# A change to a kernel

A Trainium2 kernel in raw Bass. Each change is traced through the code before it is run; then its result is given, and at the end why.

## The inputs

The reference program's inputs, by name, type and shape:

~~~text
x: float32 [4, 256, 128]
ctx_1024: float32 [4, 512, 128]
L0_attn_Wq: float32 [128, 128]
L0_attn_bq: float32 [128]
L0_attn_Wk: float32 [128, 128]
L0_attn_bk: float32 [128]
L0_attn_Wv: float32 [128, 128]
L0_attn_bv: float32 [128]
L0_attn_Wo: float32 [128, 128]
L0_attn_bo: float32 [128]
L0_xattn_Wq: float32 [128, 128]
L0_xattn_bq: float32 [128]
L0_xattn_Wk: float32 [128, 128]
L0_xattn_bk: float32 [128]
L0_xattn_Wv: float32 [128, 128]
L0_xattn_bv: float32 [128]
L0_ffn_Wr: float32 [8, 128]
L0_ffn_br: float32 [8]
L0_ffn_W1: float32 [8, 512, 128]
L0_ffn_b1: float32 [8, 512]
L0_ffn_W2: float32 [8, 128, 512]
L0_ffn_b2: float32 [8, 128]
~~~

## The kernel

This version passes the check below. Parts that the changes do not touch are left out, as marked.

~~~python
from contextlib import ExitStack
import concourse.bass as bass
from concourse import mybir
F32 = mybir.dt.float32
BF16 = mybir.dt.bfloat16
I32 = mybir.dt.int32
U32 = mybir.dt.uint32
ALU = mybir.AluOpType
ACT = mybir.ActivationFunctionType
AX = mybir.AxisListType
P = 128
B, S, D = 4, 256, 128
NT = S // P
TILES = B * NT
H = 16
DK = D // H
SK = 512
KT = SK // P
E, FF = 8, 512
FC = FF // P
PARTS = 3
PAIRS = PARTS * PARTS * DK
VW = 32
EPS = 1e-5
DECAY = 0.25
REGION = B * S + P
ROWS = E * REGION + P
LATE = S // P + 1
XW = D + 4
NOBODY = 1 << 20
FT = (B * S - E) // P + E
FT_OFTEN = FT - 2
EBITS, EWORD = 3, 8
RBITS, RWORD = 7, 3
FTE = -(-FT // EWORD) * EWORD
FTR = -(-FT // RWORD) * RWORD
FTP = max(FTE, FTR)
assert E <= 1 << EBITS and ROWS // P <= 1 << RBITS
WBUF = 6
ZBUF = 4
ONES2 = 0x3F803F80
TCOLS = S + 2 * E
SHUT = -1e30
CEIL = 1e30
UNITS = [(0, 0, 4), (0, 4, 4), (1, 0, 8), (0, 8, 4), (0, 12, 4), (1, 8, 8)]
NU = len(UNITS)
KBUF = 3
EBUF = 7
START = [("proj", 0, 0), ("proj", 1, 0), ("rouse", 0, 8), ("max", 0, 0), ("max", 0, 1), ("max", 0, 2),
         ("max", 0, 3), ("shift", 0, 0), ("max", 0, 4), ("max", 0, 5), ("shift", 0, 1)]
ROUND = [("pv", -1, 2), ("max", 1, 0), ("pv", -1, 3), ("evac", -1, 0), ("max", 1, 1), ("x2t", -2, 0),
         ("max", 1, 2), ("turn", -1, 0), ("exp", 0, 0), ("exp", 0, 1), ("back", -1, 0), ("out", -1, 0),
         ("exp", 0, 2), ("norm1", -1, 0), ("proj", 2, 0), ("route", -2, 0), ("exp", 0, 3), ("exp", 0, 4),
         ("x1t", -1, 0), ("exp", 0, 5), ("max", 1, 3), ("q2", -1, 0), ("pv", 0, 0), ("relu", -1, 0),
         ("pv", 0, 1), ("rank", -2, 0), ("shift", 1, 0), ("max", 1, 4), ("max", 1, 5), ("cross", -1, 0),
         ("ctx", 0, 0), ("shift", 1, 1), ("norm2", -1, 0)]
CHAIN = [("pv", -1, 2), ("pv", -1, 3), ("evac", -1, 0), ("turn", -1, 0), ("back", -1, 0), ("out", -1, 0),
         ("x2t", -2, 0), ("warm", -1, 8), ("norm1", -1, 0), ("route", -2, 0), ("x1t", -1, 0),
         ("warm", -1, 2), ("q2", -1, 0), ("rank", -2, 0), ("warm", -1, 1), ("relu", -1, 0), ("cross", -1, 0),
         ("warm", -1, 6), ("norm2", -1, 0), ("x2t", -1, 0), ("warm", -1, 2), ("route", -1, 0),
         ("rank", -1, 0), ("warm", -1, 18)]
def schedule():
    out = list(START)
    for r in range(B):
        out += [(kind, r + rel, u) for kind, rel, u in ROUND if 0 <= r + rel < B and (r > 0 or rel >= 0)]
    return out + [(kind, B + rel, u) for kind, rel, u in CHAIN]
def expert_schedule(first, past):
    out = [("gather", first, 0)]
    for i in range(first, past + 1):
        out += [("gather", i + 1, 0), ("up", i, 0), ("down", i - 1, 0)]
    return [p for p in out if first <= p[1] < past]
USES = {"proj": "mmm", "ctx": "mm", "max": "s", "shift": "m", "exp": "s", "back": "m", "out": "m",
        "x1t": "m", "q2": "m", "relu": "s", "cross": "m", "x2t": "m", "route": "m", "rank": "m",
        "gather": "m", "up": "s", "down": "m"}
def slots(order):
    at = {"s": 0, "m": 0}
    out = {}
    for piece in order:
        for j, ring in enumerate(USES.get(piece[0], "")):
            out[(*piece, j)] = (at[ring] % 2, at[ring] // 2)
            at[ring] += 1
    return out
def decoder_kernel(nc, xtok, xT, ctxT, wts, cols, rows, w1T, w2T, b1c, b2r, tables, out):
    order = schedule()
    spans = [(0, FT_OFTEN), (FT_OFTEN, FT)]
    place = slots(order + expert_schedule(*spans[0]) + expert_schedule(*spans[1]))
    norm_at = {p: n + 1 for n, p in enumerate(q for q in order if q[0] in ("out", "cross"))}
    norms = len(norm_at)
    WQ, WK, WV, WO, XQ, XK, XV, WR = range(8)
    BQ, BK, XBQ, XBK, BV = range(5)
    BO, XBV, BR = range(3)
    parts_dram = nc.dram_tensor("parts_dram", [B, 2, PARTS, DK, H, S], BF16, kind="Internal").ap()
    sorted_dram = nc.dram_tensor("sorted_dram", [ROWS, XW], F32, kind="Internal").ap()
    with ExitStack() as ctx:
        def sb(name, shape, dt=F32):
            return ctx.enter_context(nc.sbuf_tensor(name, shape, dt))
        def psum(name, cols_):
            return ctx.enter_context(nc.psum_tensor(name, [P, cols_], F32))
        def sem(name):
            return ctx.enter_context(nc.semaphore(name))
        w_sb = sb("w_sb", [P, 7 * D + E])
        cols_sb = sb("cols_sb", [P, 5])
        rows_sb = sb("rows_sb", [P, 2 * D + E])
        xT_sb = sb("xT_sb", [P, B * S])
        x_sb = sb("x_sb", [P, TILES, D])
        ctxT_sb = sb("ctxT_sb", [P, B * SK])
# ... lines 107 to 110 left out
        def W(i):
            return w_sb[:, i * D:(i + 1) * D] if i < WR else w_sb[:, WR * D:WR * D + E]
        def R(i):
            return rows_sb[:, i * D:(i + 1) * D] if i < BR else rows_sb[:, BR * D:BR * D + E]
        ident = sb("ident", [P, P])
        identb = sb("identb", [P, P], BF16)
        maskb = sb("maskb", [P, 4, P], BF16)
        before = sb("before", [P, P], BF16)
        onesb = sb("onesb", [P, P], BF16)
        blank = sb("blank", [P, XW])
        mhalf = sb("mhalf", [P, NT])
        ones = sb("ones", [2, S], BF16)
        decay = tab_sb[:, 0:S]
        rank8 = tab_sb[:, S:S + E]
        region = tab_sb[:, S + E:S + 2 * E]
        fills = tab_sb[0:1, S + 2 * E:S + 3 * E]
        lower = tab_sb[0:1, S + 3 * E:S + 3 * E + E * E].rearrange("p (a b) -> p a b", a=E)
        number = tab_sb[0:1, S + 3 * E + E * E:S + 3 * E + E * E + FTP * E].rearrange("p (i e) -> p i e", e=E)
        eplace = tab_sb[0:1, NTAB - 2 * FTP:NTAB - FTP]
        rplace = tab_sb[0:1, NTAB - FTP:NTAB]
        rest = sb("rest", [P, 2, S])
        parts = sb("parts", [P, 2, 2, PARTS, S], BF16)
        qx = sb("qx", [P, B, H, S], BF16)
        kx = sb("kx", [P, B, H, S], BF16)
        vx = sb("vx", [P, KBUF, NT, H, VW])
        mx = sb("mx", [P, 2, H, NT])
# ... lines 137 to 185 left out
        xres = [room[:, at + k * D:at + (k + 1) * D] for k in range(2)]
        token_room = qx[:, :, :, :].rearrange("p b h t -> p (b h t)").bitcast(F32)
        xt = [token_room[:, i * XW:(i + 1) * XW] for i in range(FT)]
        yo = [token_room[:, FT * XW + i * D:FT * XW + (i + 1) * D] for i in range(FT)]
# ... lines 190 to 195 left out
        ps_m = [psum(f"ps_m{i}", 512) for i in range(2)]
        ps_o = psum("ps_o", 1024)
        s_full = [sem(f"s_full{i}") for i in range(2)]
        s_free = [sem(f"s_free{i}") for i in range(2)]
        m_full = [sem(f"m_full{i}") for i in range(2)]
        m_free = [sem(f"m_free{i}") for i in range(2)]
        ring = {"s": (ps_s, s_full, s_free), "m": (ps_m, m_full, m_free)}
        ld_w = sem("ld_w")
        ld_rows = sem("ld_rows")
        ld_qk = sem("ld_qk")
        ld_x0 = sem("ld_x0")
        ld_cols = sem("ld_cols")
        ld_wv = sem("ld_wv")
        ld_xT = sem("ld_xT")
        ld_x = sem("ld_x")
        ld_ctx = [sem(f"ld_ctx{i}") for i in range(2)]
        ld_ffn = sem("ld_ffn")
        stored = [[sem(f"stored{b}_{w}") for w in range(2)] for b in range(B)]
        spread = [[sem(f"spread{b}_{half}") for half in range(2 if b == 0 else 1)] for b in range(B)]
        shifted = [[sem(f"shifted{b}_{u}") for u in range(2)] for b in range(B)]
        pool_done = sem("pool_done")
        consts = sem("consts")
        ones_ready = sem("ones_ready")
        ones_rows = sem("ones_rows")
        residual_ready = sem("residual_ready")
        dve = sem("dve")
        var_ready = sem("var_ready")
        rstd_ready = sem("rstd_ready")
        vx_ready = sem("vx_ready")
        first_part = sem("first_part")
        parts_ready = sem("parts_ready")
        mhi_ready = sem("mhi_ready")
# ... lines 228 to 250 left out
        def filled(eng, name, piece, j=0):
            slot, n = place[(*piece, j)]
            eng.wait_ge(ring[name][1][slot], n + 1)
            return ring[name][0][slot], ring[name][2][slot]
        def taken(eng, name, piece, j=0):
            slot, n = place[(*piece, j)]
            eng.wait_ge(ring[name][2][slot], n + 1)
        def vacant(pe, name, piece, j=0):
            slot, n = place[(*piece, j)]
            if n:
                pe.wait_ge(ring[name][2][slot], n)
            return ring[name][0][slot], ring[name][1][slot]
        def word_values(eng, words, k, bits, per_word, top):
            word = eng.value_load(words[0:1, k:k + 1], min_val=0, max_val=(1 << bits * per_word) - 1)
            return [((word >> bits * i) & ((1 << bits) - 1)).with_bounds(min_val=0, max_val=top)
                    for i in range(per_word)]
        def tile_experts(eng):
            return [e for k in range(FTE // EWORD) for e in word_values(eng, eword32, k, EBITS, EWORD, E - 1)]
        def tile_count(eng):
            return eng.value_load(ntiles32[0:1, 0:1], min_val=0, max_val=FT)
        @block.sync
        def _(sp):
            sp.dma_start(w_sb[:, 0:2 * D], wts[:, 0:2 * D]).then_inc(ld_qk, 16)
            sp.dma_start(w_sb[:, 2 * D:3 * D], wts[:, 2 * D:3 * D]).then_inc(ld_wv, 16)
            sp.dma_start(xT_sb[:, S:2 * S], xT[:, S:2 * S]).then_inc(ld_xT, 16)
            sp.wait_ge(ones_ready, 1)
            sp.dma_start(kx[PAIRS:PAIRS + 2, :, :, :].rearrange("o b h t -> o (b h) t"),
                         ones[:, :].unsqueeze(1).to_broadcast([2, B * H, S])).then_inc(ones_rows, 16)
            span = B * SK // 2
            for piece in order:
                kind, b, u = piece
                if kind == "proj":
                    def store(w, i):
                        sp.dma_start(parts_dram[b, w, i].rearrange("d h t -> h d t"), parts[:, b % 2, w, i, :])\
                            .then_inc(stored[b][w], 16)
                    for w in range(2):
                        sp.wait_ge(first_part, 2 * b + w + 1)
                        store(w, 0)
                    for w in range(2):
                        for i in range(1, PARTS):
                            sp.wait_ge(parts_ready, 4 * b + 2 * w + i)
                            store(w, i)
                    for part in range(2 if b == 0 else 1):
                        n = H // 2 if b == 0 else H
                        heads = slice(part * n, (part + 1) * n)
                        q_rows, k_rows = [parts_dram[b, w, :, :, heads, :].rearrange("i d h t -> i d (h t)") for w in range(2)]
                        sp.wait_ge(stored[b][0], 16 * PARTS)
                        for c in range(PARTS):
                            sp.dma_start(qx[c * PARTS * DK:(c + 1) * PARTS * DK, b, heads, :],
                                         q_rows[c].unsqueeze(0).to_broadcast([PARTS, DK, n * S])).then_inc(spread[b][part], 16)
                        sp.wait_ge(stored[b][1], 16 * PARTS)
                        sp.dma_start(kx[0:PAIRS, b, heads, :], k_rows.rearrange("i d n -> (i d) n").unsqueeze(0)
                                     .to_broadcast([PARTS, PARTS * DK, n * S])).then_inc(spread[b][part], 16)
                    if b == 0:
                        sp.dma_start(tab_sb[:, 0:TCOLS], tables[:, 0:TCOLS]).then_inc(ld_tab, 16)
                        sp.dma_start(tab_sb[0:1, TCOLS:], tables[0:1, TCOLS:]).then_inc(ld_tab, 16)
                        sp.dma_start(xT_sb[:, 2 * S:], xT[:, 2 * S:]).then_inc(ld_xT, 16)
                    if b == 1:
                        sp.dma_start(w_sb[:, 3 * D:], wts[:, 3 * D:]).then_inc(ld_w, 16)
                        sp.dma_start(ctxT_sb[:, 0:span], ctxT[:, 0:span]).then_inc(ld_ctx[0], 16)
                        sp.dma_start(x_sb[:, :, :], xtok.rearrange("(n p) d -> p n d", p=P)).then_inc(ld_x, 16)
                    if b == 2:
                        sp.dma_start(b1_sb[:, :], b1c).then_inc(ld_ffn, 16)
                        sp.wait_ge(blank_ready, 1)
                        sp.dma_start(sorted_dram[E * REGION:, :], blank[:, :]).then_inc(blanked, 16)
                        sp.dma_start(ctxT_sb[:, span:], ctxT[:, span:]).then_inc(ld_ctx[1], 16)
                        sp.dma_start(b2_sb[:, :, :].rearrange("p e d -> p (e d)"), b2r.partition_broadcast(P))\
                            .then_inc(ld_b2, 16)
                if kind == "max" and 0 <= NU * (b - 1) + u < E:
                    e = NU * (b - 1) + u
                    filled(sp, "s", piece)
                    sp.dma_start(w2_sb[:, e, :, :].rearrange("p c d -> p (c d)"), w2T[:, e * FC * D:(e + 1) * FC * D])\
                        .then_inc(ld_ffn, 16)
                if kind == "rank" and b == B - 2:
                    sp.wait_ge(ends_ready, 1)
                    for e in range(E):
                        row = sp.value_load(end32[0:1, e:e + 1], min_val=0, max_val=(E - 1) * REGION + (B - 1) * S)
                        sp.dma_start(sorted_dram[bass.ds(row, LATE * P), :].rearrange("(n p) w -> p n w", p=P),
                                     blank[:, :].unsqueeze(1).to_broadcast([P, LATE, XW])).then_inc(blanked, 16)
                if kind == "shift":
                    taken(sp, "m", piece)
                    heads = slice(u * H // 2, (u + 1) * H // 2)
                    for i in range(2):
                        sp.dma_start(qx[PAIRS + i:PAIRS + i + 1, b, heads, :].rearrange("o h (t q) -> o (h t) q", t=NT),
                                     mshift[:, b % 2, u, i, :]).then_inc(shifted[b][u], 16)
            sp.wait_ge(table_ready, 1)
            experts, blocks = [], []
            def load_w1(i):
                if i == len(experts):
                    experts.extend(word_values(sp, eword32, i // EWORD, EBITS, EWORD, E - 1))
                if i >= WBUF:
                    filled(sp, "s", ("up", i - WBUF, 0))
                sp.dma_start(w1_t[i % WBUF].rearrange("p (a f) -> p a f", a=1),
                             w1T.rearrange("p (e f) -> p e f", e=E)[:, bass.ds(experts[i], 1), :])\
                             .then_inc(w1_full[i % WBUF], 16)
            def load_tokens(i):
                if i == len(blocks):
                    blocks.extend(word_values(sp, rword32, i // RWORD, RBITS, RWORD, E * REGION // P))
                if i == 0:
                    sp.wait_ge(placed, 16 * TILES)
                sp.dma_start(xt[i], sorted_dram[bass.ds(blocks[i] * P, P), :]).then_inc(xt_full[i], 16)
            for i in range(2):
                load_w1(i)
            sp.wait_ge(table_ready, 2)
            for i in range(FT_OFTEN):
                load_tokens(i)
                if i + 2 < FT_OFTEN:
                    load_w1(i + 2)
            with sp.If(tile_count(sp) > FT_OFTEN):
                for i in range(FT_OFTEN, FT):
                    load_w1(i)
                    load_tokens(i)
        @block.gpsimd
        def _(pool):
            pool.dma_start(cols_sb[:, :], cols).then_inc(ld_cols, 16)
            signals = {}
            def own(ins, signal=pool_done):
                signals[signal.name] = signals.get(signal.name, 0) + 1
                ins.then_inc(signal, 1)
                pool.wait_ge(signal, signals[signal.name])
            own(pool.memset(ident[:, :], 0.0))
            own(pool.memset(maskb[:, :, :], 0.0))
            own(pool.affine_select(out=ident[:, :], in_=ident[:, :], compare_op=ALU.not_equal, fill=1.0, base=0,
                                   pattern=[[-1, P]], channel_multiplier=1))
            own(pool.affine_select(out=maskb[:, :, :], in_=maskb[:, :, :], compare_op=ALU.is_ge, fill=SHUT, base=0,
                                   pattern=[[0, 4], [-1, P]], channel_multiplier=1))
            own(pool.tensor_copy(identb[:, :], ident[:, :]), consts)
            pool.dma_start(rows_sb[:, :], rows.partition_broadcast(P)).then_inc(ld_rows, 16)
            own(pool.memset(blank[:, :], 0.0))
            own(pool.memset(blank[:, D:D + 1].bitcast(I32), NOBODY), blank_ready)
            own(pool.memset(mhalf[:, :], -0.5))
            own(pool.memset(x2[:, :, D:XW], 0.0))
            own(pool.iota(x2[:, :, D].bitcast(I32), pattern=[[P, TILES]], base=0, channel_multiplier=1))
            own(pool.memset(onesb[:, :], 1.0))
            own(pool.affine_select(out=before[:, :], in_=onesb[:, :], compare_op=ALU.is_gt, fill=0.0, base=0,
                                   pattern=[[1, P]], channel_multiplier=-1))
            pool.wait_ge(ld_tab, 32)
            own(pool.tensor_copy(regionb[:, :], region[0:1, :]), consts)
            pool.wait_ge(ld_x, 16)
            pool.wait_ge(ld_rows, 16)
            own(pool.tensor_tensor(x_sb[:, :, :], x_sb[:, :, :],
                                   R(BO).unsqueeze(1).to_broadcast([P, TILES, D]), ALU.add), residual_ready)
            for kind, b, u in order:
                if kind in ("out", "cross"):
                    pool.wait_ge(var_ready, norm_at[(kind, b, u)])
                    k = 0 if kind == "out" else 1
                    own(pool.tensor_tensor(rstd[:, k, :], var[:, k, :], mhalf[:, 0:NT], ALU.pow), rstd_ready)
                if kind == "rank":
                    if b == B - 1:
                        pool.wait_ge(blanked, 16 * (E + 1))
                    pool.wait_ge(ranked, b + 1)
                    for n in range(b * NT, (b + 1) * NT):
                        pool.indirect_dma_start(out=sorted_dram, out_offset=bass.IndirectOffsetOnAxis(ap=slot32[:, n:n + 1], axis=0),
                                                in_=x2[:, n, :], in_offset=None).then_inc(placed, 16)
            def write_tile(i):
                pool.wait_ge(yo_ready, i + 1)
                pool.indirect_dma_start(out=out, out_offset=bass.IndirectOffsetOnAxis(
                    ap=xt[i][:, D:D + 1].bitcast(I32), axis=0), in_=yo[i], in_offset=None,
                    bounds_check=B * S - 1, oob_is_err=False).then_inc(done, 16)
            def write_tiles(first, past):
                for i in range(first, past):
                    write_tile(i)
                pool.wait_ge(done, 16 * past)
            pool.wait_ge(table_ready, 1)
            count = tile_count(pool)
            write_tiles(*spans[0])
            with pool.If(count > FT_OFTEN):
                write_tiles(*spans[1])
        @block.scalar
        def _(act):
            act.dma_start(xT_sb[:, 0:S], xT[:, 0:S]).then_inc(ld_x0, 16)
            act.wait_ge(ld_cols, 16)
            for piece in order:
                kind, b, u = piece
                if kind == "proj":
                    if b >= 2:
                        for w in range(2):
                            act.wait_ge(stored[b - 2][w], 16 * PARTS)
                    for w in range(2):
                        y, _f = filled(act, "m", piece, w)
                        act.activation(parts[:, b % 2, w, 0, :], y[:, 0:S], ACT.Identity,
                                       bias=cols_sb[:, BQ + w:BQ + w + 1]).then_inc(first_part, 1)
                    vp, free = filled(act, "m", piece, 2)
                    act.wait_ge(vx_ready, 1)
                    if b >= KBUF:
                        act.wait_ge(pv_done, 4 * (b - KBUF + 1))
                    act.activation(vx[:, b % KBUF, :, :, 0:DK].rearrange("p t h d -> p (t h) d"),
                                   vp[:, 0:NT * D].rearrange("p (t h d) -> p (t h) d", t=NT, h=H), ACT.Copy)\
                                   .then_inc(free, 1)
                if kind == "ctx":
                    k2, free = filled(act, "m", piece, 0)
                    if b >= KBUF:
                        filled(act, "s", ("relu", b - KBUF, 0))
                    act.activation(k2T[:, b % KBUF, :], k2[:, :], ACT.Identity, bias=cols_sb[:, XBK:XBK + 1])\
                        .then_inc(free, 1)
                if kind == "shift":
# ... lines 447 to 450 left out
                if kind == "exp":
                    sc, free = filled(act, "s", piece)
                    k = NU * b + u
                    if k >= EBUF:
                        ob, ou = divmod(k - EBUF, NU)
                        act.wait_ge(pv_done, 4 * ob + (2 if ou < 3 else 4))
                    act.activation(es[:, k % EBUF, :], sc[:, :], ACT.Exp, scale=float(DK) ** -0.5).then_inc(free, 1)
                if kind == "evac":
                    act.wait_ge(pv_done, 4 * b + 4)
# ... lines 460 to 464 left out
                if kind == "back":
                    at, free = filled(act, "m", piece)
                    act.activation(attnT[:, :], at[:, 0:S], ACT.Identity, bias=cols_sb[:, BV:BV + 1]).then_inc(free, 1)
                if kind == "x1t":
                    at, free = filled(act, "m", piece)
                    act.activation(x1T[:, :], at[:, 0:S], ACT.Copy).then_inc(free, 1)
                if kind == "q2":
                    at, free = filled(act, "m", piece)
                    act.activation(q2T[:, :], at[:, 0:S], ACT.Identity, bias=cols_sb[:, XBQ:XBQ + 1]).then_inc(free, 1)
                if kind == "relu":
                    at, free = filled(act, "s", piece)
# ... lines 476 to 484 left out
            def deviation(i):
                act.wait_ge(vart_ready, i + 1)
                act.activation(devt[:, i % ZBUF:i % ZBUF + 1], vart[:, i % ZBUF:i % ZBUF + 1], ACT.Sqrt)\
                    .then_inc(devt_ready, 1)
            def tiles(first, past):
                for piece in expert_schedule(first, past):
                    kind, i, _u = piece
                    if kind == "gather" and i - 3 >= first:
                        deviation(i - 3)
                    if kind == "gather":
# ... lines 495 to 498 left out
                    if kind == "up":
# ... lines 500 to 502 left out
                        for c in range(FC):
                            ins = act.activation(hT[i % 2][:, c * P:(c + 1) * P], at[:, c * P:(c + 1) * P], ACT.Relu,
                                                 bias=b1_sb[:, bass.ds(experts[i] * FC + c, 1)])
                        ins.then_inc(free, 1)
                for i in range(past - 3, past):
                    if i >= first:
                        deviation(i)
            tiles(*spans[0])
            with act.If(count > FT_OFTEN):
                tiles(*spans[1])
        @block.tensor
        def _(pe):
            pe.wait_ge(ld_x0, 16)
            pe.wait_ge(ld_qk, 16)
            def keep_warm(times):
                for _i in range(times):
                    pe.matmul(ps_o[:, 0:512], identb[:, :], maskb[:, :, :], start=True, stop=True)
            for piece in order:
                kind, b, u = piece
                if kind == "proj":
                    if b:
                        pe.wait_ge(ld_xT, 16 if b == 1 else 32)
                    xTb = xT_sb[:, b * S:(b + 1) * S]
                    for w in (WQ, WK):
                        y, full = vacant(pe, "m", piece, w)
                        pe.matmul(y[:, 0:S], W(w), xTb, start=True, stop=True).then_inc(full, 1)
                    if b == 0:
                        pe.wait_ge(ld_wv, 16)
                    v, full = vacant(pe, "m", piece, 2)
                    for t in range(NT):
                        mm = pe.matmul(v[:, t * D:(t + 1) * D], xTb[:, t * P:(t + 1) * P], W(WV), start=True, stop=True)
                    mm.then_inc(full, 1)
                if kind == "ctx":
                    pe.wait_ge(ld_ctx[2 * b // B], 16)
                    pe.wait_ge(ld_w, 16)
                    cT = ctxT_sb[:, b * SK:(b + 1) * SK]
                    k2, full = vacant(pe, "m", piece, 0)
                    pe.matmul(k2[:, :], W(XK), cT, start=True, stop=True).then_inc(full, 1)
                    v, full = vacant(pe, "m", piece, 1)
                    for t in range(KT):
                        mm = pe.matmul(v[:, t * D:(t + 1) * D], cT[:, t * P:(t + 1) * P], W(XV), start=True, stop=True)
                    mm.then_inc(full, 1)
                if kind == "rouse":
                    pe.wait_ge(consts, 1)
                    keep_warm(u)
                if kind == "max":
                    if u == 0 or b == 0 and u == NU // 2:
                        pe.wait_ge(spread[b][u // (NU // 2) if b == 0 else 0], 16 * (PARTS + 1))
                    sc, full = vacant(pe, "s", piece)
                    t, h0, _n = max_unit(u)
                    keys = (t + 1) * P
                    hs = 512 // keys
                    for bank in range(2):
                        o = sc[:, bank * 512:(bank + 1) * 512].rearrange("p (h k) -> p h k", h=hs)
                        pe.matmul(o[:, :, t * P:keys], identb[:, :], maskb[:, 0:hs, :], start=True, stop=False,
                                  skip_group_check=True)
                        for j in range(hs):
                            h = h0 + bank * hs + j
                            mm = pe.matmul(o[:, j, :], qx[0:PAIRS, b, h, t * P:(t + 1) * P], kx[0:PAIRS, b, h, 0:keys],
                                           start=False, stop=(j == hs - 1), skip_group_check=True)
                    mm.then_inc(full, 1)
                if kind == "warm":
                    pe.wait_ge(attn_ready, B)
                    keep_warm(u)
                if kind == "shift":
                    for last in (NU // 2 * (u + 1) - 2, NU // 2 * (u + 1) - 1):
                        taken(pe, "s", ("max", b, last))
                    mt, full = vacant(pe, "m", piece)
                    pe.transpose(mt[0:H, 0:P], mx[:, b % 2, u * H // 2:(u + 1) * H // 2, :].rearrange("p h t -> p (h t)"),
                                 ident[:, :]).then_inc(full, 1)
                if kind == "exp":
                    if u % (NU // 2) == 0:
                        pe.wait_ge(shifted[b][u // (NU // 2)], 32)
                        if b == 0 and u == 0:
                            pe.wait_ge(ones_rows, 16)
                    sc, full = vacant(pe, "s", piece)
                    kt, h0, n = UNITS[u]
                    qs = S - kt * P
                    for j in range(n):
                        h = h0 + j
                        mm = pe.matmul(sc[:, j * qs:(j + 1) * qs], kx[0:PAIRS + 2, b, h, kt * P:(kt + 1) * P],
                                       qx[0:PAIRS + 2, b, h, kt * P:S], start=True, stop=True)
                    mm.then_inc(full, 1)
                if kind == "pv":
                    pe.wait_ge(p_ready, NU * b + (3 if u < 2 else 6))
                    if u == 0:
                        taken(pe, "m", ("proj", b, 0), 2)
                        if b:
                            pe.wait_ge(attn_ready, b)
                    for kt in range(NT):
                        for j in range(4):
# ... lines 594 to 596 left out
                            mm = pe.matmul(ps_o[VW * j:VW * (j + 1), u * S + kt * P:(u + 1) * S], vx[:, b % KBUF, kt, h, :],
                                           es[:, (NU * b + k) % EBUF, at:at + qs], start=(kt == 0), stop=(kt == 1))
                    mm.then_inc(pv_done, 1)
                if kind == "turn":
# ... lines 601 to 612 left out
                if kind == "out":
                    taken(pe, "m", ("back", b, 0))
                    y, full = vacant(pe, "m", piece)
                    for t in range(NT):
                        mm = pe.matmul(y[:, t * D:(t + 1) * D], attnT[:, t * P:(t + 1) * P], W(WO), start=True, stop=True)
                    mm.then_inc(full, 1)
                if kind == "x1t":
# ... lines 620 to 624 left out
                if kind == "q2":
                    taken(pe, "m", ("x1t", b, 0))
                    at, full = vacant(pe, "m", piece)
                    pe.matmul(at[:, 0:S], W(XQ), x1T[:, :], start=True, stop=True).then_inc(full, 1)
                if kind == "relu":
                    taken(pe, "m", ("q2", b, 0))
                    taken(pe, "m", ("ctx", b, 0))
                    at, full = vacant(pe, "s", piece)
                    for k in range(KT):
                        mm = pe.matmul(at[:, k * S:(k + 1) * S], k2T[:, b % KBUF, k * P:(k + 1) * P], q2T[:, :],
                                       start=True, stop=True)
                    mm.then_inc(full, 1)
                if kind == "cross":
# ... lines 638 to 651 left out
                if kind == "route":
                    taken(pe, "m", ("x2t", b, 0))
                    at, full = vacant(pe, "m", piece)
                    for t in range(NT):
                        mm = pe.matmul(at[:, t * E:(t + 1) * E], x2T[:, t * P:(t + 1) * P], W(WR),
                                       start=True, stop=True)
                    mm.then_inc(full, 1)
                if kind == "rank":
# ... lines 660 to 663 left out
                    for t in range(NT + 1):
                        n = b * NT + t
                        o = at[:, t * E:(t + 1) * E]
                        if t < NT:
                            pe.matmul(o, onesb[0:1, :], regionb[0:1, :], start=True, stop=False)
                            pe.matmul(o, before[:, :], hotb[:, n, :], start=False, stop=(n == 0))
                        for m in range(n):
                            mm = pe.matmul(o, onesb[:, :], hotb[:, m, :], start=(m == 0 and t == NT), stop=(m == n - 1))
                    mm.then_inc(full, 1)
            pe.wait_ge(ld_ffn, 16 * (E + 1))
# ... lines 674 to 677 left out
            def tiles(first, past):
                for piece in expert_schedule(first, past):
# ... lines 680 to 684 left out
                    if kind == "up":
# ... lines 686 to 688 left out
                        for c in range(FC):
                            mm = pe.matmul(at[:, c * P:(c + 1) * P], w1_t[i % WBUF][:, c * P:(c + 1) * P], xsT[i % 2],
                                           start=True, stop=True)
                        mm.then_inc(full, 1)
                    if kind == "down":
# ... lines 694 to 704 left out
        def _(v):
            link = [0]
            def mark(ins):
                link[0] += 1
                ins.then_inc(dve, 1)
                return link[0]
            def own(ins):
                v.wait_ge(dve, mark(ins))
            def variance(k):
                for t in range(NT):
                    ins = v.bn_stats(stats[:, t, :], z[k][:, t, :])
                own(ins)
                for t in range(NT):
                    ins = v.bn_aggr(mv[:, k, t, :], stats[:, t, :])
                own(ins)
                v.tensor_scalar(var[:, k, :], mv[:, k, :, 1], EPS, None, ALU.add).then_inc(var_ready, 1)
            def normalise(k, dst, ready):
                for t in range(NT):
                    ins = v.tensor_scalar(dst[:, t, :], z[k][:, t, :], mv[:, k, t, 0:1], rstd[:, k, t:t + 1],
                                          ALU.subtract, ALU.mult)
                ins.then_inc(ready, 1)
            v.memset(ones[:, :].bitcast(U32), ONES2).then_inc(ones_ready, 1)
            v.memset(vx[:, :, :, :, :].rearrange("p b t h w -> p (b t h) w")[:, :, DK + 1:VW], 0.0)
            v.memset(vx[:, :, :, :, :].rearrange("p b t h w -> p (b t h) w")[:, :, DK:DK + 1], 1.0)\
                .then_inc(vx_ready, 1)
            for piece in order:
                kind, b, u = piece
                if kind == "proj":
                    if b == 0:
                        v.wait_ge(ld_cols, 16)
                    if b >= 2:
                        for w in range(2):
                            v.wait_ge(stored[b - 2][w], 16 * PARTS)
                    for w in range(2):
                        p = [parts[:, b % 2, w, i, :] for i in range(PARTS)]
                        y, free = filled(v, "m", piece, w)
                        v.wait_ge(first_part, 2 * b + w + 1)
                        v.scalar_tensor_tensor(out=rest[:, w, :], in0=y[:, 0:S], scalar=cols_sb[:, BQ + w:BQ + w + 1],
                                               in1=p[0], op0=ALU.add, op1=ALU.subtract).then_inc(free, 1)
                        taken(v, "m", piece, w)
                        v.tensor_copy(p[1], rest[:, w, :]).then_inc(parts_ready, 1)
                        v.wait_ge(parts_ready, 4 * b + 2 * w + 1)
                        v.tensor_tensor(p[2], rest[:, w, :], p[1], ALU.subtract).then_inc(parts_ready, 1)
                if kind == "ctx":
                    vp, free = filled(v, "m", piece, 1)
                    v.wait_ge(ld_rows, 16)
                    if b >= KBUF:
                        filled(v, "m", ("cross", b - KBUF, 0))
                    v.tensor_tensor(v2[:, b % KBUF, :, :], vp[:, :].rearrange("p (k d) -> p k d", k=KT),
                                    R(XBV).unsqueeze(1).to_broadcast([P, KT, D]), ALU.add).then_inc(free, 1)
                if kind == "max":
                    sc, free = filled(v, "s", piece)
                    t, h0, n = max_unit(u)
                    if u == 0 and b >= 2:
                        filled(v, "m", ("shift", b - 2, 1))
                    v.tensor_reduce(mx[:, b % 2, h0:h0 + n, t], sc[:, :].rearrange("p (h k) -> p h k", h=n), AX.X,
# ... lines 761 to 767 left out
                if kind == "exp":
# ... lines 769 to 771 left out
                    qs = S - kt * P
                    e = es[:, (NU * b + u) % EBUF, :].rearrange("p (h q) -> p h q", h=nh)
                    v.scalar_tensor_tensor(out=e, in0=e, scalar=CEIL, in1=decay[:, 0:qs].unsqueeze(1).to_broadcast([P, nh, qs]),
                                           op0=ALU.min, op1=ALU.mult).then_inc(p_ready, 1)
                if kind == "turn":
# ... lines 777 to 780 left out
                    for t in range(NT):
                        ins = v.reciprocal(rden[:, t, :], o[:, t, :, DK])
                    own(ins)
                    for t in range(NT):
                        ins = v.tensor_tensor(attn[:, t, :].rearrange("p (h d) -> p h d", h=H), o[:, t, :, 0:DK],
                                              rden[:, t, :].unsqueeze(2).to_broadcast([P, H, DK]), ALU.mult)
                        if t == 0:
                            own(ins)
# ... lines 789 to 815 left out
                if kind == "route":
# ... lines 817 to 819 left out
                    v.tensor_tensor(lg[:, :, :], at[:, 0:NT * E].rearrange("p (t e) -> p t e", t=NT),
                                    R(BR).unsqueeze(1).to_broadcast([P, NT, E]), ALU.add).then_inc(free, 1)
                    taken(v, "m", piece)
                    own(v.tensor_reduce(lgmax[:, :], lg[:, :, :], AX.X, ALU.max))
# ... lines 824 to 828 left out
                    v.tensor_tensor(hotb[:, b * NT:(b + 1) * NT, :], hot[:, :, :],
                                    lgmax[:, :].unsqueeze(2).to_broadcast([P, NT, E]), ALU.is_equal)\
                                    .then_inc(hot_ready, 1)
                if kind == "rank":
# ... lines 833 to 841 left out
            taken(v, "m", ("rank", B - 1, 0))
            own(v.tensor_tensor(more[:, :, :], total[:, :].unsqueeze(2).to_broadcast([1, E, E]),
                                fills.unsqueeze(1).to_broadcast([1, E, E]), ALU.is_gt))
            own(v.tensor_reduce(ntile[:, :], more[:, :, :], AX.X, ALU.add))
            own(v.tensor_tensor(more[:, :, :], lower, ntile[:, :].unsqueeze(1).to_broadcast([1, E, E]), ALU.mult))
            own(v.tensor_reduce(ends[:, :], more[:, :, :], AX.X, ALU.add))
            own(v.tensor_tensor(past[:, :, :], ends[:, :].unsqueeze(1).to_broadcast([1, FTP, E]), number, ALU.is_le))
            own(v.tensor_reduce(texp[:, :], past[:, :, :], AX.X, ALU.add))
            own(v.tensor_tensor(past2[:, :, :], past[:, :, :], ntile[:, :].unsqueeze(1).to_broadcast([1, FTP, E]), ALU.mult))
            own(v.tensor_reduce(tfirst[:, :], past2[:, :, :], AX.X, ALU.add))
            own(v.scalar_tensor_tensor(out=past[:, :, 0], in0=texp[:, :], scalar=E - 1.0, in1=eplace,
# ... lines 853 to 866 left out
            def residual(i):
                v.wait_ge(xt_full[i], 16)
                return v.tensor_tensor(xres[i % 2], xt[i][:, 0:D],
                                       b2_sb[:, bass.ds(experts[i], 1), :].rearrange("p a d -> p (a d)"), ALU.add)
            def normalise_tile(i):
                k = i % ZBUF
                v.wait_ge(devt_ready, i + 1)
                own(v.reciprocal(rstdt[:, k:k + 1], devt[:, k:k + 1]))
                v.tensor_scalar(yo[i], zt[k], mvt[:, k, 0:1], rstdt[:, k:k + 1], ALU.subtract, ALU.mult)\
                    .then_inc(yo_ready, 1)
# ... lines 877 to 898 left out
NTAB = S + 3 * E + E * E + FTP * E + 2 * FTP
def shape_tables(np):
    late = np.arange(S)[None, :] - np.arange(P)[:, None]
    decay = np.where(late >= 0, np.maximum(late, 1).astype(np.float64) ** -DECAY, 0.0)
    e = np.arange(E)
    flat = [E - e, REGION * e, P * e, (e[None, :] <= e[:, None]).ravel(), np.repeat(np.arange(FTP), E),
            1 << EBITS * (np.arange(FTP) % EWORD), 1 << RBITS * (np.arange(FTP) % RWORD)]
    flat = np.concatenate(flat)
    return np.concatenate([decay, np.broadcast_to(flat, (P, flat.size))], axis=1).astype(np.float32)
def max_unit(u):
    half, k = divmod(u, NU // 2)
    return (0, 8 * half, 8) if k == 0 else (1, 8 * half + 4 * (k - 1), 4)
def where(kt, h):
    for k, (t, h0, n) in enumerate(UNITS):
        if t == kt and h0 <= h < h0 + n:
            return k, (h - h0) * (S - kt * P)
def kernel(**inputs):
# ... lines 916 to 935 left out
    for name, v in arrays.items():
        arrays[name] = np.ascontiguousarray(v)
        args.append(nc.dram_tensor(name, v.shape, mybir.dt.from_np(v.dtype), kind="ExternalInput").ap())
    args.append(nc.dram_tensor("out", (B * S, D), F32, kind="ExternalOutput").ap())
# ... lines 940 to 943 left out
~~~

## The check

Each version is built for the chip and then run in the instruction-level simulator with its race detector on. The run must end, and the outputs must be finite and agree with the reference within bounds. A version can fail by a data race, a semaphore race, a deadlock, NaN or inf, wrong values, a read of memory that it has not written, or a refusal by the build. The simulator fills memory that was never written with NaN and refuses most reads of bytes that still belong to an earlier tile.

## Change 1, to the kernel above

~~~diff
--- before.py
+++ after.py
@@ -45,6 +45,7 @@
 UNITS = [(0, 0, 4), (0, 4, 4), (1, 0, 8), (0, 8, 4), (0, 12, 4), (1, 8, 8)]
 NU = len(UNITS)
 KBUF = 3
+SPREADS = 2 * PARTS * PARTS
 EBUF = 7
 START = [("proj", 0, 0), ("proj", 1, 0), ("rouse", 0, 8), ("max", 0, 0), ("max", 0, 1), ("max", 0, 2),
          ("max", 0, 3), ("shift", 0, 0), ("max", 0, 4), ("max", 0, 5), ("shift", 0, 1)]
@@ -89,7 +90,6 @@
     WQ, WK, WV, WO, XQ, XK, XV, WR = range(8)
     BQ, BK, XBQ, XBK, BV = range(5)
     BO, XBV, BR = range(3)
-    parts_dram = nc.dram_tensor("parts_dram", [B, 2, PARTS, DK, H, S], BF16, kind="Internal").ap()
     sorted_dram = nc.dram_tensor("sorted_dram", [ROWS, XW], F32, kind="Internal").ap()
     with ExitStack() as ctx:
         def sb(name, shape, dt=F32):
@@ -120,6 +120,8 @@
         blank = sb("blank", [P, XW])
         mhalf = sb("mhalf", [P, NT])
         ones = sb("ones", [2, S], BF16)
+        w_turned = sb("w_turned", [P, 2, D])
+        qkb_sb = sb("qkb_sb", [P, 2])
         decay = tab_sb[:, 0:S]
         rank8 = tab_sb[:, S:S + E]
         region = tab_sb[:, S + E:S + 2 * E]
@@ -205,13 +207,14 @@
         ld_qk = sem("ld_qk")
         ld_x0 = sem("ld_x0")
         ld_cols = sem("ld_cols")
+        ld_qkb = sem("ld_qkb")
+        w_ready = sem("w_ready")
         ld_wv = sem("ld_wv")
-        ld_xT = sem("ld_xT")
+        ld_xT = [sem(f"ld_xT{i}") for i in range(2)]
         ld_x = sem("ld_x")
         ld_ctx = [sem(f"ld_ctx{i}") for i in range(2)]
         ld_ffn = sem("ld_ffn")
-        stored = [[sem(f"stored{b}_{w}") for w in range(2)] for b in range(B)]
-        spread = [[sem(f"spread{b}_{half}") for half in range(2 if b == 0 else 1)] for b in range(B)]
+        spread = [sem(f"spread{b}") for b in range(B)]
         shifted = [[sem(f"shifted{b}_{u}") for u in range(2)] for b in range(B)]
         pool_done = sem("pool_done")
         consts = sem("consts")
@@ -272,7 +275,7 @@
         def _(sp):
             sp.dma_start(w_sb[:, 0:2 * D], wts[:, 0:2 * D]).then_inc(ld_qk, 16)
             sp.dma_start(w_sb[:, 2 * D:3 * D], wts[:, 2 * D:3 * D]).then_inc(ld_wv, 16)
-            sp.dma_start(xT_sb[:, S:2 * S], xT[:, S:2 * S]).then_inc(ld_xT, 16)
+            sp.dma_start(xT_sb[:, S:2 * S], xT[:, S:2 * S]).then_inc(ld_xT[0], 16)
             sp.wait_ge(ones_ready, 1)
             sp.dma_start(kx[PAIRS:PAIRS + 2, :, :, :].rearrange("o b h t -> o (b h) t"),
                          ones[:, :].unsqueeze(1).to_broadcast([2, B * H, S])).then_inc(ones_rows, 16)
@@ -280,31 +283,21 @@
             for piece in order:
                 kind, b, u = piece
                 if kind == "proj":
-                    def store(w, i):
-                        sp.dma_start(parts_dram[b, w, i].rearrange("d h t -> h d t"), parts[:, b % 2, w, i, :])\
-                            .then_inc(stored[b][w], 16)
+                    def spread_part(w, i):
+                        for k in range(PARTS):
+                            row = (PARTS * i + k if w == 0 else PARTS * k + i) * DK
+                            sp.dma_start((qx, kx)[w][row:row + DK, b, :, :], parts[:, b % 2, w, i, :]).then_inc(spread[b], 16)
                     for w in range(2):
                         sp.wait_ge(first_part, 2 * b + w + 1)
-                        store(w, 0)
+                        spread_part(w, 0)
                     for w in range(2):
                         for i in range(1, PARTS):
                             sp.wait_ge(parts_ready, 4 * b + 2 * w + i)
-                            store(w, i)
-                    for part in range(2 if b == 0 else 1):
-                        n = H // 2 if b == 0 else H
-                        heads = slice(part * n, (part + 1) * n)
-                        q_rows, k_rows = [parts_dram[b, w, :, :, heads, :].rearrange("i d h t -> i d (h t)") for w in range(2)]
-                        sp.wait_ge(stored[b][0], 16 * PARTS)
-                        for c in range(PARTS):
-                            sp.dma_start(qx[c * PARTS * DK:(c + 1) * PARTS * DK, b, heads, :],
-                                         q_rows[c].unsqueeze(0).to_broadcast([PARTS, DK, n * S])).then_inc(spread[b][part], 16)
-                        sp.wait_ge(stored[b][1], 16 * PARTS)
-                        sp.dma_start(kx[0:PAIRS, b, heads, :], k_rows.rearrange("i d n -> (i d) n").unsqueeze(0)
-                                     .to_broadcast([PARTS, PARTS * DK, n * S])).then_inc(spread[b][part], 16)
+                            spread_part(w, i)
                     if b == 0:
                         sp.dma_start(tab_sb[:, 0:TCOLS], tables[:, 0:TCOLS]).then_inc(ld_tab, 16)
                         sp.dma_start(tab_sb[0:1, TCOLS:], tables[0:1, TCOLS:]).then_inc(ld_tab, 16)
-                        sp.dma_start(xT_sb[:, 2 * S:], xT[:, 2 * S:]).then_inc(ld_xT, 16)
+                        sp.dma_start(xT_sb[:, 2 * S:], xT[:, 2 * S:]).then_inc(ld_xT[1], 16)
                     if b == 1:
                         sp.dma_start(w_sb[:, 3 * D:], wts[:, 3 * D:]).then_inc(ld_w, 16)
                         sp.dma_start(ctxT_sb[:, 0:span], ctxT[:, 0:span]).then_inc(ld_ctx[0], 16)
@@ -362,6 +355,7 @@
                     load_tokens(i)
         @block.gpsimd
         def _(pool):
+            pool.dma_start(qkb_sb[:, :], cols[:, BQ:BK + 1].rearrange("(h d) k -> d h k", d=DK)).then_inc(ld_qkb, 16)
             pool.dma_start(cols_sb[:, :], cols).then_inc(ld_cols, 16)
             signals = {}
             def own(ins, signal=pool_done):
@@ -419,17 +413,17 @@
         @block.scalar
         def _(act):
             act.dma_start(xT_sb[:, 0:S], xT[:, 0:S]).then_inc(ld_x0, 16)
+            act.wait_ge(ld_qkb, 16)
             act.wait_ge(ld_cols, 16)
             for piece in order:
                 kind, b, u = piece
                 if kind == "proj":
                     if b >= 2:
-                        for w in range(2):
-                            act.wait_ge(stored[b - 2][w], 16 * PARTS)
+                        act.wait_ge(spread[b - 2], 16 * SPREADS)
                     for w in range(2):
                         y, _f = filled(act, "m", piece, w)
                         act.activation(parts[:, b % 2, w, 0, :], y[:, 0:S], ACT.Identity,
-                                       bias=cols_sb[:, BQ + w:BQ + w + 1]).then_inc(first_part, 1)
+                                       bias=qkb_sb[:, w:w + 1]).then_inc(first_part, 1)
                     vp, free = filled(act, "m", piece, 2)
                     act.wait_ge(vx_ready, 1)
                     if b >= KBUF:
@@ -513,7 +507,7 @@
         @block.tensor
         def _(pe):
             pe.wait_ge(ld_x0, 16)
-            pe.wait_ge(ld_qk, 16)
+            pe.wait_ge(w_ready, 1)
             def keep_warm(times):
                 for _i in range(times):
                     pe.matmul(ps_o[:, 0:512], identb[:, :], maskb[:, :, :], start=True, stop=True)
@@ -521,11 +515,11 @@
                 kind, b, u = piece
                 if kind == "proj":
                     if b:
-                        pe.wait_ge(ld_xT, 16 if b == 1 else 32)
+                        pe.wait_ge(ld_xT[b // 2], 16)
                     xTb = xT_sb[:, b * S:(b + 1) * S]
                     for w in (WQ, WK):
                         y, full = vacant(pe, "m", piece, w)
-                        pe.matmul(y[:, 0:S], W(w), xTb, start=True, stop=True).then_inc(full, 1)
+                        pe.matmul(y[:, 0:S], w_turned[:, w, :], xTb, start=True, stop=True).then_inc(full, 1)
                     if b == 0:
                         pe.wait_ge(ld_wv, 16)
                     v, full = vacant(pe, "m", piece, 2)
@@ -546,8 +540,8 @@
                     pe.wait_ge(consts, 1)
                     keep_warm(u)
                 if kind == "max":
-                    if u == 0 or b == 0 and u == NU // 2:
-                        pe.wait_ge(spread[b][u // (NU // 2) if b == 0 else 0], 16 * (PARTS + 1))
+                    if u == 0:
+                        pe.wait_ge(spread[b], 16 * SPREADS)
                     sc, full = vacant(pe, "s", piece)
                     t, h0, _n = max_unit(u)
                     keys = (t + 1) * P
@@ -727,19 +721,21 @@
             v.memset(vx[:, :, :, :, :].rearrange("p b t h w -> p (b t h) w")[:, :, DK + 1:VW], 0.0)
             v.memset(vx[:, :, :, :, :].rearrange("p b t h w -> p (b t h) w")[:, :, DK:DK + 1], 1.0)\
                 .then_inc(vx_ready, 1)
+            v.wait_ge(ld_qk, 16)
+            v.tensor_copy(w_turned[:, :, :].rearrange("p w (d h) -> p w d h", d=DK),
+                          w_sb[:, 0:2 * D].rearrange("p (w h d) -> p w d h", w=2, d=DK)).then_inc(w_ready, 1)
             for piece in order:
                 kind, b, u = piece
                 if kind == "proj":
                     if b == 0:
-                        v.wait_ge(ld_cols, 16)
+                        v.wait_ge(ld_qkb, 16)
                     if b >= 2:
-                        for w in range(2):
-                            v.wait_ge(stored[b - 2][w], 16 * PARTS)
+                        v.wait_ge(spread[b - 2], 16 * SPREADS)
                     for w in range(2):
                         p = [parts[:, b % 2, w, i, :] for i in range(PARTS)]
                         y, free = filled(v, "m", piece, w)
                         v.wait_ge(first_part, 2 * b + w + 1)
-                        v.scalar_tensor_tensor(out=rest[:, w, :], in0=y[:, 0:S], scalar=cols_sb[:, BQ + w:BQ + w + 1],
+                        v.scalar_tensor_tensor(out=rest[:, w, :], in0=y[:, 0:S], scalar=qkb_sb[:, w:w + 1],
                                                in1=p[0], op0=ALU.add, op1=ALU.subtract).then_inc(free, 1)
                         taken(v, "m", piece, w)
                         v.tensor_copy(p[1], rest[:, w, :]).then_inc(parts_ready, 1)
~~~

### Trace

1. Hunks in order.
- `SPREADS = 2 * PARTS * PARTS` = 18. `parts_dram` is dropped.
- New SBUF tensors are `w_turned` [128, 2, 128] fp32 and `qkb_sb` [128, 2] fp32.
- Semaphores: `ld_qkb` and `w_ready` are added, `ld_xT` becomes a pair, `stored` is removed, and `spread` is one per batch.
- SP: the DRAM round trip is replaced by `spread_part`, with direct SBUF to SBUF DMAs into `qx` and `kx`. The xT loads go to `ld_xT[0]` and `ld_xT[1]`.
- Pool: a DMA of permuted biases goes into `qkb_sb`.
- ScalarE: waits on `ld_qkb` and on `spread[b - 2]`, with the bias from `qkb_sb`.
- PE: waits on `w_ready`, `ld_xT[b // 2]` and `spread[b]`, with the stationary operand from `w_turned`.
- VectorE: a copy into `w_turned`, waits on `ld_qkb` and `spread[b - 2]`, and the scalar from `qkb_sb`.

2. Weight permutation. The copy writes `w_turned` viewed as `p w (d h) -> p w d h` with d=8, so h=16. It reads `w_sb[:, 0:2 * D]` as `p (w h d) -> p w d h`, w=2, d=8, h=16. Both views are [128, 2, 8, 16]. Output column d*16+h of w takes input column h*8+d. For d=3, h=5, column 53 takes column 43. The matmul then puts head 5, component 3 on PSUM partition 53. Each operand has the partition dim plus three free dims, fp32 in SBUF on both sides, and each start is element aligned. That fits the four-dim operand layout.

3. Bias permutation. Do the biases follow the same order? `cols[:, BQ:BK + 1].rearrange("(h d) k -> d h k", d=DK)` is [8, 16, 2], 256 elements, and `qkb_sb` is [128, 2], also 256. Flat order gives row d*16+h = cols row h*8+d. Row 53 takes row 43, equal to the weight case. Column w is 0 for Q and 1 for K, matching `qkb_sb[:, w:w + 1]`. The innermost run is two adjacent words, so the last dim is contiguous.

4. Shapes of the spread DMAs. The destination `qx[row:row + DK, b, :, :]` is [8, 16, 256] and the source `parts[:, b % 2, w, i, :]` is [128, 256]. Both have 32768 elements. Would unequal shapes be refused? The kernel that passes issued `qx[c * PARTS * DK:...]`, [24, 8, 256] for batch 0, against a broadcast [3, 8, 2048], so the builder pairs by element order at equal count.
Flat order pairs partition d*16+h, token t, with row+d, head h, token t. That is the turned layout exactly. The Trainium skill's DMA page warns that an SBUF side pattern whose later dim steps whole partitions mis-addresses. Here the source steps partitions in dim 0 (128) and the destination in dim 0 (8), while h and t stay inside a partition row. As written, neither side has the faulty form.

5. Row placement. Before, Q row 24c + 8r + d held part c for every r, and K row 24r + 8i + d held part i for every r. Now:
- w=0: row = (3i + k)*8. i=0 gives 0, 8, 16; i=1 gives 24, 32, 40; i=2 gives 48, 56, 64. Part i fills rows 24i to 24i+23.
- w=1: row = (3k + i)*8. i=0 gives 0, 24, 48; i=1 gives 8, 32, 56; i=2 gives 16, 40, 64.
Both match. All of rows 0 to 71 are written once each, and rows 72 and 73 stay with `ones_rows` and `shifted`. No destination overlaps another, so missing order between the 18 DMAs is harmless.

6. Sources before the DMAs. `spread_part(w, 0)` follows `sp.wait_ge(first_part, 2 * b + w + 1)`: values 1, 2 for b=0; 5, 6 for b=2; 7, 8 for b=3. ScalarE raises it once per w on the writing activation. Parts 1 and 2 follow `parts_ready` at 4b+2w+i: 1, 2, 3, 4 for b=0 and 13 to 16 for b=3. VectorE raises it on the `tensor_copy` of p[1] and then on the subtract into p[2], each covering 128 partitions. No source byte is unwritten.

7. Count on `spread[b]`. Two w at part 0 with three copies give 6; two w times parts 1 and 2 times three give 12. The total is 18, or 288 increments. Several DMAs in flight share this semaphore, and the skill's DMA page warns that a partial threshold can be met by increments of a different DMA. Every wait, on PE, ScalarE and VectorE, is `16 * SPREADS` = 288, the full total, so only all 18 completions meet it. The old half-batch threshold is removed along with its half semaphore, and the u == 3 wait of batch 0 is no longer needed because u == 0 already covers all heads.

8. Reuse of `parts`. Batch 2 writes slot 0, which batch 0 filled. ScalarE waits `spread[0]` at 288 before its activations, and VectorE waits the same before its copies. Batch 3 uses `spread[1]`. Batches 0 and 1 have fresh slots. The old wait covered only the DRAM stores, which were then the readers; now the spreads are the readers and are all covered.

9. Readers of `qx` and `kx`. PE at `max` with u == 0 waits 288 for its batch, before any read of rows 0 to 71. `exp` for the same batch comes later in PE order and adds `shifted`, plus `ones_rows` at its first use. The later `token_room` over `qx` is loaded after `placed`, downstream of PE's use of the spreads. No spread for a batch can be unfinished there.

10. `ld_xT`. b=1 gives index 0; b=2 and b=3 give index 1. Each semaphore has one DMA of 16. Columns S:2S belong to index 0 and 2S onward to index 1. Batch 0 is covered by `ld_x0`. Closed.

11. Does PE lose an order by dropping `ld_qk`? Its first projection reads `w_turned`, written by the copy that raises `w_ready`, and that copy follows `v.wait_ge(ld_qk, 16)`. `W(WV)` keeps `ld_wv`; the later weights keep `ld_w`. The copy comes before VectorE's piece loop and depends only on a DMA that SP issues first, so it forms no cycle.

12. Bias waits. ScalarE waits `ld_qkb` and still waits `ld_cols` for its BV, XBQ and XBK biases. VectorE waits `ld_qkb` before its scalar read and reads only `qkb_sb` in the printed lines. If an omitted VectorE line read `cols_sb`, `first_part` would carry ScalarE's earlier `ld_cols` wait.

13. Removed waits and progress. SP no longer blocks on `stored`. ScalarE at proj 2 needs the spreads of batch 0, which SP issues at its first piece, needing only `first_part` 2 and `parts_ready` 4. Those are reached in proj 0 before any wait on later work. No cycle appears. No printed line still names `stored` or `parts_dram`.

14. Space. Growth is 1024 bytes for `w_turned` and 8 bytes, before padding, for `qkb_sb` per partition. Allocations in the omitted lines keep the total from being formed. This stays a small residual risk.

15. Weighing. No fault was followed to a failure. The riskiest new access is the [128, 256] to [8, 16, 256] SBUF DMA, closed for values by the turned weight and bias order and for ordering by `pe.wait_ge(spread[b], 16 * SPREADS)`. The remaining doubt is a refusal by the build over space or a DMA pattern. The forecast is a pass.

Verdict before the run: it passes the check (chance of passing: 88 in 100).

### Result

The version passed the check. It also gave the right result on a Trainium2 chip.

## Why change 1 passed

A near version failed with a semaphore race:

~~~text
SemaphoreRace: SP (I-83) increments semaphore 114:ld_xT from 16 to 32 and is not ordered after PE (I-1661)'s wait for it >= 16, which can be met by SP (I-54) (incremented it to 16) and also by this update: on hardware the wait may pass after either.
~~~

From that version to this one (the hunks that bear on the fault; 7 others are left out):

~~~diff
--- before.py
+++ after.py
@@ -206,6 +208,8 @@
         ld_x0 = sem("ld_x0")
         ld_cols = sem("ld_cols")
+        ld_qkb = sem("ld_qkb")
+        w_ready = sem("w_ready")
         ld_wv = sem("ld_wv")
-        ld_xT = sem("ld_xT")
+        ld_xT = [sem(f"ld_xT{i}") for i in range(2)]
         ld_x = sem("ld_x")
         ld_ctx = [sem(f"ld_ctx{i}") for i in range(2)]
@@ -272,5 +276,5 @@
             sp.dma_start(w_sb[:, 0:2 * D], wts[:, 0:2 * D]).then_inc(ld_qk, 16)
             sp.dma_start(w_sb[:, 2 * D:3 * D], wts[:, 2 * D:3 * D]).then_inc(ld_wv, 16)
-            sp.dma_start(xT_sb[:, S:2 * S], xT[:, S:2 * S]).then_inc(ld_xT, 16)
+            sp.dma_start(xT_sb[:, S:2 * S], xT[:, S:2 * S]).then_inc(ld_xT[0], 16)
             sp.wait_ge(ones_ready, 1)
             sp.dma_start(kx[PAIRS:PAIRS + 2, :, :, :].rearrange("o b h t -> o (b h) t"),
@@ -294,5 +298,5 @@
                         sp.dma_start(tab_sb[:, 0:TCOLS], tables[:, 0:TCOLS]).then_inc(ld_tab, 16)
                         sp.dma_start(tab_sb[0:1, TCOLS:], tables[0:1, TCOLS:]).then_inc(ld_tab, 16)
-                        sp.dma_start(xT_sb[:, 2 * S:], xT[:, 2 * S:]).then_inc(ld_xT, 16)
+                        sp.dma_start(xT_sb[:, 2 * S:], xT[:, 2 * S:]).then_inc(ld_xT[1], 16)
                     if b == 1:
                         sp.dma_start(w_sb[:, 3 * D:], wts[:, 3 * D:]).then_inc(ld_w, 16)
@@ -510,9 +516,9 @@
                 if kind == "proj":
                     if b:
-                        pe.wait_ge(ld_xT, 16 if b == 1 else 32)
+                        pe.wait_ge(ld_xT[b // 2], 16)
                     xTb = xT_sb[:, b * S:(b + 1) * S]
                     for w in (WQ, WK):
                         y, full = vacant(pe, "m", piece, w)
-                        pe.matmul(y[:, 0:S], W(w), xTb, start=True, stop=True).then_inc(full, 1)
+                        pe.matmul(y[:, 0:S], w_turned[:, w, :], xTb, start=True, stop=True).then_inc(full, 1)
                     if b == 0:
                         pe.wait_ge(ld_wv, 16)
~~~

The place most open to breakage was `ld_xT`. In the near version both xT loads raise it by 16, and PE waits for 16 at b=1. The message names this: SP (I-83) takes it from 16 to 32, unordered after PE (I-1661)'s wait, which SP (I-54) can also meet. No printed line makes SP wait for PE's projection 1 or for the first load's 16: before its `spread_part` calls SP waits on `first_part` and `parts_ready` of batch 0, which can be met before that wait. The message supplies the race rule. The skill's DMA page gives the hardware reason: two DMAs in flight on one semaphore can mix engine completions, so 16 does not prove the first landed.

Now `pe.wait_ge(ld_xT[b // 2], 16)` has one DMA behind each semaphore: index 0 for b=1, index 1 for b=2 and 3.

The original also shared `ld_xT` and passed. Its SP waited for 48 on each `stored[0][w]` before the second load. That likely explains the difference: it gives no printed edge from PE, but an increment ordered after the ones that the wait counted is safe too. No printed line waits on SP for the first load's 16, so that order is not proven here.

The other risk is layout. SP copies partition d*16+h to row d, head h, which the turned weights and `qkb_sb` supply. The printed hunks show that the near version multiplies by `W(w)` and has no `ld_qkb`. Unless a left-out line reorders the weights and biases in another way, its values were wrong too; its run stopped at the race, so this was not tested.

The trace in hindsight. Steps 2 to 5 and 7 decided it, with step 10's "Each semaphore has one DMA of 16" closing the near version's race, though it did not ask what sharing would do. Step 13 is loose: "needing only `first_part` 2 and `parts_ready` 4" omits `sp.wait_ge(ones_ready, 1)`, which precedes the piece loop; VectorE's first memset meets it, so its conclusion stands. Recounted: 6 + 12 = 18 DMAs, 288 increments, 1024 bytes for `w_turned`. Step 4's pairing by element order was inferred, and step 9's `token_room` order, step 12 and step 14 lean on left-out lines. The pass settles the doubts about space and the DMA pattern in the build, and the chip run gave the right result.

To carry over. When a change removes waits between two DMA issues that share a semaphore, check that the second one's increments are ordered after the wait for the first one's 16 or after the first one's increments, that every wait is for the full total, or that each load has its own semaphore. When a bounce through DRAM becomes a direct SBUF copy, check that producer weights and biases give the partition order the copy needs.
